# A change to a kernel

A Trainium2 kernel in Tile for eight cores. Each change is traced through the code before it is run; then its result is given, and at the end why.

## The inputs

From the reference program:

~~~python
kernel_name = 'mk_audio_tower_d1_tok_audfeat256_c0a4a2'
~~~

The reference program's inputs, by name, type and shape, before any split over the cores:

~~~text
x: bfloat16 [128, 1000, 16]
L0_tok_W: bfloat16 [256, 256]
L0_tok_b: bfloat16 [256]
L0_tok_gamma: bfloat16 [256]
L0_tok_beta: bfloat16 [256]
L0_attn_Wq: bfloat16 [256, 256]
L0_attn_bq: bfloat16 [256]
L0_attn_Wk: bfloat16 [256, 256]
L0_attn_bk: bfloat16 [256]
L0_attn_Wv: bfloat16 [256, 256]
L0_attn_bv: bfloat16 [256]
L0_attn_scale: bfloat16 [1]
L0_ffn_router_w1: bfloat16 [256, 128]
L0_ffn_router_b1: bfloat16 [128]
L0_ffn_router_w2: bfloat16 [128, 6]
L0_ffn_router_b2: bfloat16 [6]
L0_ffn_expert_w1: bfloat16 [6, 256, 256]
L0_ffn_expert_b1: bfloat16 [6, 256]
L0_ffn_expert_w2: bfloat16 [6, 256, 256]
L0_ffn_expert_b2: bfloat16 [6, 256]
L0_ffn_expert_w3: bfloat16 [6, 256, 256]
L0_ffn_expert_b3: bfloat16 [6, 256]
~~~

## The kernel

This version passes the check below.

~~~python
from concourse import mybir, bass
from concourse.libnrt import PhysicalAddress, get_dma_mask_from_physical, logical_to_physical_core_id
from concourse.masks import make_identity
BF = mybir.dt.bfloat16
F32 = mybir.dt.float32
ALU = mybir.AluOpType
ACT = mybir.ActivationFunctionType
AX = mybir.AxisListType
T = 124
NB = 16
GB = 4
GS = [2, 2, 4, 4, 2, 2]
D = 256
E = 6
def input_shard_spec():
    return {"x": (("core_a", "core_b", "hbm"), None, None)}
def kernel(tc, ins, outs):
    nc = tc.nc
    out = outs[0]
    V, S, PE, PL = nc.vector, nc.scalar, nc.tensor, nc.gpsimd
    I = {k.replace("L0_", ""): v for k, v in ins.items()}
    with (
        tc.sbuf_pool(name="const", bufs=1) as cp,
        tc.sbuf_pool(name="keep", bufs=1) as kp,
        tc.sbuf_pool(name="work", bufs=4) as wp,
        tc.psum_pool(name="psa", bufs=4) as ppa,
        tc.psum_pool(name="psm", bufs=4) as ppm,
        nc.allow_non_contiguous_dma("small parameter loads"),
    ):
        def ps(shape, dt=F32):
            return ppa.tile(shape, dt, name="pa", tag="pa")
        def pm(shape, dt=F32):
            return ppm.tile(shape, dt, name="pm", tag="pm")
        xin = cp.tile([125, NB, 128], BF, name="xin")
        def load_x(b, n):
            nc.sync.dma_start(out=xin[:, b:b + n, :],
                              in_=ins["x"][b:b + n].rearrange("b (r s) f -> r b (s f)", s=8))
        ident = cp.tile([128, 128], BF, name="ident")
        make_identity(nc, ident[:])
        cen = cp.tile([128, 2, 256], BF, name="cen")
        V.memset(cen[:], -1.0 / D)
        for c in range(2):
            V.tensor_scalar(cen[:, c, 128 * c:128 * c + 128], ident[:], -1.0 / D, None, ALU.add)
        def load(name, src, shape, eng=None):
            t = cp.tile(shape, BF, name=name)
            (eng or nc.sync).dma_start(out=t[:], in_=src)
            return t
        def wload(name, key, eng):
            return load(name, I[key].rearrange("(c p) i -> p c i", p=128), [128, 2, 256], eng)
        Wn = wload("Wn", "tok_W", nc.sync)
        Wq = wload("Wq", "attn_Wq", nc.scalar)
        load_x(0, 2)
        Wk = wload("Wk", "attn_Wk", nc.scalar)
        braw = load("braw", I["tok_b"][:].unsqueeze(0), [1, 256])
        Wv = wload("Wv", "attn_Wv", nc.scalar)
        gam = load("gam", I["tok_gamma"][:].partition_broadcast(T), [T, 256])
        scl = load("scl", I["attn_scale"][:].partition_broadcast(128), [128, 1], nc.gpsimd)
        bet = load("bet", I["tok_beta"][:].partition_broadcast(T), [T, 256])
        rows = cp.tile([27, 128], BF, name="rows")
        nc.gpsimd.dma_start(out=rows[24:26], in_=I["attn_bq"].rearrange("(c p) -> c p", p=128))
        load_x(2, 2)
        nc.gpsimd.dma_start(out=rows[26:27], in_=I["ffn_router_b1"][:].unsqueeze(0))
        bvb = load("bvb", I["attn_bv"][:].partition_broadcast(T), [T, 256])
        nc.gpsimd.dma_start(out=rows[0:12], in_=I["ffn_expert_b1"].rearrange("e (c p) -> (e c) p", p=128))
        load_x(4, 4)
        nc.gpsimd.dma_start(out=rows[12:24], in_=I["ffn_expert_b2"].rearrange("e (c p) -> (e c) p", p=128))
        rw1 = load("rw1", I["ffn_router_w1"].rearrange("(c p) i -> p c i", p=128), [128, 2, 128])
        rw2 = load("rw2", I["ffn_router_w2"][:, :], [128, E])
        rb2 = load("rb2", I["ffn_router_b2"][:].partition_broadcast(T), [T, E])
        W1 = load("W1", I["ffn_expert_w1"].rearrange("e (c p) i -> p (e c) i", p=128), [128, E * 2, 256])
        W2 = load("W2", I["ffn_expert_w2"].rearrange("e (c p) i -> p (e c) i", p=128), [128, E * 2, 256])
        b3z = cp.tile([128, GB, 256], BF, name="b3z")
        PL.memset(b3z[:], 0.0)
        for b in range(GB):
            nc.sync.dma_start(out=b3z[32 * b:32 * b + E, b], in_=I["ffn_expert_b3"][:, :])
        W3 = load("W3", I["ffn_expert_w3"].rearrange("e (c p) i -> p (e c) i", p=128), [128, E * 2, 256])
        load_x(8, 4)
        load_x(12, 4)
        ones = cp.tile([128, 128], BF, name="ones")
        V.memset(ones[:], 1.0)
        bz = cp.tile([128, 256], BF, name="bz")
        V.memset(bz[:], 0.0)
        eps = cp.tile([128, GB], F32, name="eps")
        V.memset(eps[:], 1e-5)
        nhalf = cp.tile([128, GB], F32, name="nhalf")
        V.memset(nhalf[:], -0.5)
        iot = cp.tile([T, E], F32, name="iot")
        for e in range(E):
            PL.memset(iot[:, e:e + 1], float(E - e))
        wz = [cp.tile([T, GB, 32], BF, name=f"wz{i}") for i in range(2)]
        for i in range(2):
            PL.memset(wz[i][:], 0.0)
        WT = cp.tile([128, 2, 256], BF, name="WT")
        pw = [ps([128, 256]) for _ in range(2)]
        for k in range(2):
            for c in range(2):
                PE.matmul(pw[k][:], Wn[:, c, k * 128:(k + 1) * 128], cen[:, c], start=(c == 0), stop=(c == 1))
        V.tensor_copy(WT[:, 0], pw[0][:])
        S.copy(WT[:, 1], pw[1][:])
        bsum = cp.tile([1, 1], F32, name="bsum")
        V.reduce_sum(bsum[:], braw[:], axis=AX.X)
        V.tensor_scalar(bsum[:], bsum[:], 1.0 / D, None, ALU.mult)
        V.tensor_scalar(bz[0:1, :], braw[:], bsum[:], None, ALU.subtract)
        xT = cp.tile([128, NB, 125], BF, name="xT")
        h2 = kp.tile([T, NB, 256], BF, name="h2")
        NG = len(GS)
        GO = [sum(GS[:i]) for i in range(NG)]
        res = [kp.tile([T, n, 256], BF, name=f"res{j}") for j, n in enumerate(GS)]
        every = [kp.tile([T, 8, n, 256], BF, name=f"every{j}") for j, n in enumerate(GS)]
        wts = [kp.tile([T, n, E], F32, name=f"wts{j}") for j, n in enumerate(GS)]
        group_of = [(g, (b - GO[g]) // 2) for g in range(NG) for b in range(GO[g], GO[g] + GS[g], 2)]
        C = {}
        def prep_attn():
            pv = ps([128, 2, 256], BF)
            for k in range(2):
                for c in range(2):
                    PE.transpose(pv[:, k, c * 128:(c + 1) * 128], Wv[:, c, k * 128:(k + 1) * 128], ident[:])
            WvT = cp.tile([128, 2, 256], BF, name="WvT")
            V.tensor_copy(WvT[:], pv[:])
            rsc = cp.tile([128, 1], F32, name="rsc")
            PL.tensor_copy(rsc[:], scl[:])
            V.reciprocal(rsc[:], rsc[:])
            pa = ps([128, 2, 256])
            for m in range(2):
                for k in range(2):
                    PE.matmul(pa[:, m], Wq[:, k, m * 128:(m + 1) * 128], Wk[:, k], start=(k == 0), stop=(k == 1))
            Am = cp.tile([128, 2, 256], BF, name="Am")
            S.activation(Am[:], pa[:], ACT.Copy, scale=rsc[:])
            pr = ps([128, 27], BF)
            PE.transpose(pr[:], rows[:], ident[:27, :27])
            cols = cp.tile([128, 27], F32, name="cols")
            V.tensor_copy(cols[:], pr[:])
            bq = cp.tile([128, 2], BF, name="bq")
            V.tensor_copy(bq[:], pr[:, 24:26])
            pc = ps([128, 2])
            for m in range(2):
                for k in range(2):
                    PE.matmul(pc[:, m:m + 1], Wk[:, k, m * 128:(m + 1) * 128], bq[:, k:k + 1], start=(k == 0), stop=(k == 1))
            cb = cp.tile([128, 2], F32, name="cb")
            V.tensor_scalar(cb[:], pc[:], rsc[:], None, ALU.mult)
            C.update(WvT=WvT, Am=Am, cols=cols, cb=cb)
        def rstd(dst, src, scale=1.0):
            PL.tensor_scalar(dst, src, scale, 1e-5, ALU.mult, ALU.add)
            PL.tensor_tensor(dst, dst, nhalf[:T, 0:2], ALU.pow)
        def stats(src, nm):
            st = wp.tile([T, 2, 6], F32, name="st_" + nm)
            mv = wp.tile([T, 2, 2], F32, name="mv_" + nm)
            for b in range(2):
                V.bn_stats(st[:, b], src[:, b])
                V.bn_aggr(mv[:, b], st[:, b])
            r = wp.tile([T, 2], F32, name="r_" + nm)
            rstd(r[:], mv[:, :, 1])
            return mv, r
        def norm(dst, src, mv, r):
            for b in range(2):
                V.tensor_scalar(dst[:, b], src[:, b], mv[:, b, 0:1], r[:, b:b + 1], ALU.subtract, ALU.mult)
        fTs, Ls = {}, {}
        def phase_a(pr):
            g, hf = group_of[pr]
            b0 = 2 * pr
            if hf == 0:
                fTs[g] = wp.tile([128, 2, GS[g] * T], BF, name=f"fT{GS[g]}", bufs=3)
                Ls[g] = wp.tile([T, GS[g], E], F32, name=f"L{GS[g]}")
            px = ps([128, 2, 126], BF)
            for b in range(2):
                PE.transpose(px[:, b, 0:125], xin[:, b0 + b], ident[:125, :125])
            S.copy(xT[:, b0:b0 + 2], px[:, :, 0:125])
            yield
            py = ps([T, 2, 256])
            ss = wp.tile([T, 2], F32, name="ss")
            sq = wp.tile([T, 256], BF, name="sq")
            for b in range(2):
                PE.matmul(py[:, b], xT[:, b0 + b, 0:T], WT[:, 0], start=True, stop=False)
                PE.matmul(py[:, b], xT[:, b0 + b, 1:T + 1], WT[:, 1], start=False, stop=False)
                PE.matmul(py[:, b], ones[:, 0:T], bz[:], start=False, stop=True)
            for b in range(2):
                S.activation(sq[:], py[:, b], ACT.Square, accum_out=ss[:, b:b + 1])
            r1 = wp.tile([T, 2], F32, name="r1")
            rstd(r1[:], ss[:], 1.0 / D)
            yield
            h = wp.tile([T, 2, 256], BF, name="h")
            for b in range(2):
                V.scalar_tensor_tensor(h[:, b], py[:, b], r1[:, b:b + 1], gam[:], ALU.mult, ALU.mult)
            V.tensor_tensor(h[:], h[:], bet[:].unsqueeze(1).to_broadcast([T, 2, 256]), ALU.add)
            mv, r2 = stats(h, "2")
            if not C:
                prep_attn()
            yield
            xn = wp.tile([T, 2, 256], BF, name="xn")
            norm(xn, h, mv, r2)
            hb = wp.tile([T, 2, 256], BF, name="hb")
            PL.tensor_tensor(hb[:], h[:], bvb[:].unsqueeze(1).to_broadcast([T, 2, 256]), ALU.add)
            yield
            N = 2 * T
            p = ps([128, 2, N], BF)
            for k in range(2):
                for b in range(2):
                    PE.transpose(p[:, k, b * T:(b + 1) * T], xn[:, b, k * 128:(k + 1) * 128], ident[:T, :T])
            xnT = wp.tile([128, 2, N], BF, name="xnT")
            S.copy(xnT[:], p[:])
            yield
            gT = wp.tile([128, 2, N], BF, name="gT")
            p = ps([128, 2, N])
            for m in range(2):
                for k in range(2):
                    PE.matmul(p[:, m], C["Am"][:, k, m * 128:(m + 1) * 128], xnT[:, k], start=(k == 0), stop=(k == 1))
            for m in range(2):
                S.activation(gT[:, m], p[:, m], ACT.Identity, bias=C["cb"][:, m:m + 1])
            vv = wp.tile([T, 2, 256], BF, name="vv")
            p = ps([T, 2, 256])
            for b in range(2):
                for k in range(2):
                    PE.matmul(p[:, b], xnT[:, k, b * T:(b + 1) * T], C["WvT"][:, k], start=(k == 0), stop=(k == 1))
            S.copy(vv[:], p[:])
            yield
            pS = ps([T, 2, T])
            for b in range(2):
                for k in range(2):
                    PE.matmul(pS[:, b], gT[:, k, b * T:(b + 1) * T], xnT[:, k, b * T:(b + 1) * T], start=(k == 0), stop=(k == 1))
            nm = wp.tile([T, 2], F32, name="nm")
            V.tensor_reduce(nm[:], pS[:], AX.X, ALU.max, negate=True)
            P = wp.tile([T, 2, T], BF, name="P")
            rs = wp.tile([T, 2], F32, name="rs")
            for b in range(2):
                S.activation(P[:, b], pS[:, b], ACT.Exp, bias=nm[:, b:b + 1], accum_out=rs[:, b:b + 1])
            yield
            pT = ps([T, 2, T], BF)
            for b in range(2):
                PE.transpose(pT[:, b], P[:, b], ident[:T, :T])
            PT = wp.tile([T, 2, T], BF, name="PT")
            V.tensor_copy(PT[:], pT[:])
            ri = wp.tile([T, 2], F32, name="ri")
            V.reciprocal(ri[:], rs[:])
            yield
            pav = ps([T, 2, 256])
            for b in range(2):
                PE.matmul(pav[:, b], PT[:, b], vv[:, b], start=True, stop=True)
            hh2 = h2[:, b0:b0 + 2]
            for b in range(2):
                V.scalar_tensor_tensor(hh2[:, b], pav[:, b], ri[:, b:b + 1], hb[:, b], ALU.mult, ALU.add)
            mv, r3 = stats(hh2, "3")
            yield
            f = wp.tile([T, 2, 256], BF, name="f")
            norm(f, hh2, mv, r3)
            p = ps([128, 2, N], BF)
            for k in range(2):
                for b in range(2):
                    PE.transpose(p[:, k, b * T:(b + 1) * T], f[:, b, k * 128:(k + 1) * 128], ident[:T, :T])
            fT = fTs[g][:, :, hf * N:(hf + 1) * N]
            S.copy(fT, p[:])
            yield
            p = ps([128, N])
            for k in range(2):
                PE.matmul(p[:], rw1[:, k], fT[:, k], start=(k == 0), stop=(k == 1))
            rh = wp.tile([128, N], BF, name="rh")
            S.activation(rh[:], p[:], ACT.Relu, bias=C["cols"][:, 26:27])
            pl = ps([T, 2, E])
            for b in range(2):
                PE.matmul(pl[:, b], rh[:, b * T:(b + 1) * T], rw2[:], start=True, stop=True)
            V.tensor_tensor(Ls[g][:, 2 * hf:2 * hf + 2], pl[:], rb2[:].unsqueeze(1).to_broadcast([T, 2, E]), ALU.add)
            yield
            if hf == GS[g] // 2 - 1:
                routing(g)
        def routing(g):
            n = GS[g]
            L = Ls[g]
            def sm(nm, *shape):
                return wp.tile([T, *shape], F32, name=f"{nm}_{n}")
            def bc(a):
                return a.unsqueeze(2).to_broadcast([T, n, E])
            def first_max(L, nm):
                m = sm("m" + nm, n)
                V.tensor_reduce(m[:], L[:], AX.X, ALU.max)
                oh = sm("oh" + nm, n, E)
                V.tensor_tensor(oh[:], L[:], bc(m[:]), ALU.is_equal)
                V.tensor_tensor(oh[:], oh[:], iot[:].unsqueeze(1).to_broadcast([T, n, E]), ALU.mult)
                k = sm("k" + nm, n)
                V.tensor_reduce(k[:], oh[:], AX.X, ALU.max)
                V.tensor_tensor(oh[:], oh[:], bc(k[:]), ALU.is_equal)
                return m, oh
            m1, oh1 = first_max(L, "1")
            d = sm("d", n, E)
            V.tensor_tensor(d[:], L[:], bc(m1[:]), ALU.subtract)
            ex = sm("ex", n, E)
            S.activation(ex[:], d[:], ACT.Exp)
            z = sm("z", n)
            V.tensor_reduce(z[:], ex[:], AX.X, ALU.add)
            V.reciprocal(z[:], z[:])
            L2 = sm("L2", n, E)
            V.scalar_tensor_tensor(L2[:], oh1[:], -1e30, d[:], ALU.mult, ALU.add)
            m2, oh2 = first_max(L2, "2")
            p2 = sm("p2", n)
            S.activation(p2[:], m2[:], ACT.Exp)
            V.scalar_tensor_tensor(p2[:], p2[:], -1.0, z[:], ALU.add, ALU.mult)
            S.activation(p2[:], p2[:], ACT.Exp)
            w1 = sm("w1", n)
            V.tensor_scalar(w1[:], p2[:], 1.0, None, ALU.add)
            V.reciprocal(w1[:], w1[:])
            w2 = sm("w2", n)
            V.tensor_tensor(w2[:], p2[:], w1[:], ALU.mult)
            V.tensor_tensor(oh1[:], oh1[:], bc(w1[:]), ALU.mult)
            V.tensor_tensor(oh2[:], oh2[:], bc(w2[:]), ALU.mult)
            V.tensor_tensor(wts[g][:], oh1[:], oh2[:], ALU.add)
            V.tensor_copy(wz[g % 2][:, 0:n, 0:E], wts[g][:])
        def moe(g):
            n = GS[g]
            N = n * T
            fT = fTs[g]
            cols = C["cols"]
            pz = pm([128, T], BF)
            PE.transpose(pz[:], wz[g % 2][:].rearrange("p b e -> p (b e)"), ident[:T, :T])
            wzT = wp.tile([128, T], BF, name="wzT")
            S.copy(wzT[:], pz[:])
            for hf in range(n // 2):
                p0 = pm([T, 2, 256])
                for j in range(2):
                    b = 2 * hf + j
                    PE.matmul(p0[:, j], wzT[:], b3z[:, b], start=True, stop=False)
                    PE.matmul(p0[:, j], ident[:T, :T], h2[:, GO[g] + b], start=False, stop=True)
                S.copy(res[g][:, 2 * hf:2 * hf + 2], p0[:])
            h1s, hhs = {}, {}
            def layer(W, src, off, e, nm):
                dst = wp.tile([128, 2, N], BF, name=f"{nm}_{n}", bufs=3)
                pp2 = pm([128, 2, N]) if n == 2 else None
                pm_ = [pp2[:, m] if n == 2 else pm([128, N])[:] for m in range(2)]
                for m in range(2):
                    for k in range(2):
                        PE.matmul(pm_[m], W[:, 2 * e + k, m * 128:(m + 1) * 128], src[:, k], start=(k == 0), stop=(k == 1))
                for m in range(2):
                    c = off + 2 * e + m
                    S.activation(dst[:, m], pm_[m], ACT.Relu, bias=cols[:, c:c + 1])
                return dst
            def l1(e):
                h1s[e] = layer(W1, fT, 0, e, "h1")
            def l2(e):
                hhs[e] = layer(W2, h1s.pop(e), 12, e, "hh")
            def l3(e):
                hh = hhs.pop(e)
                for hf in range(n // 2):
                    p = pm([T, 2, 256])
                    for j in range(2):
                        b = 2 * hf + j
                        for k in range(2):
                            PE.matmul(p[:, j], hh[:, k, b * T:(b + 1) * T], W3[:, 2 * e + k], start=(k == 0), stop=(k == 1))
                    for j in range(2):
                        b = 2 * hf + j
                        V.scalar_tensor_tensor(res[g][:, b], p[:, j], wts[g][:, b, e:e + 1], res[g][:, b], ALU.mult, ALU.add)
            for s in range(E + 2):
                if s < E:
                    l1(s)
                if 1 <= s <= E:
                    l2(s - 1)
                if s >= 2:
                    l3(s - 2)
                yield
        o_ = out.rearrange("(r b) p d -> p r b d", r=8)
        o = [o_[:, :, GO[g]:GO[g] + GS[g]] for g in range(NG)]
        with tc.collective(replica_groups=[list(range(8))], shared_outs=[e[:] for e in every], sems=NG) as cc:
            def send(gs):
                for arm in tc.SwitchCoreId([mybir.EngineType.Pool, mybir.EngineType.SP], n=512):
                    lg = arm.logical
                    r = lg % 8
                    p0 = logical_to_physical_core_id(lg - r, arm.node_id_4, trn_type="TRN2")
                    pa0 = PhysicalAddress.from_phys(p0, node_id=arm.node_id_4)
                    mask = get_dma_mask_from_physical(arm.pa.phys, p0)
                    for g in gs:
                        if r != 0:
                            cc.remote_dma(every[g][:, r], res[g][:], remote_sem=cc.sems[g], pid=pa0.pnc,
                                          routing_id=arm.pa.rid, dma_engine_mask=mask)
                        else:
                            if g == 0:
                                cc.wait_entry_barrier(synchronizes=[every[0][:]])
                            nc.sync.dma_start(out=o[g][:, 0], in_=res[g][:])
                            cc.wait_inc(cc.sems[g], 3 * 16 + 4 * 8, acquire=[every[g][:]])
                            for r2 in range(1, 8):
                                nc.sync.dma_start(out=o[g][:, r2], in_=every[g][:, r2])
            A_END = [0, 1.5, 2.6, 3.4, 5.6, 7.4, 10, 12.5]
            A_LEN = 4.5
            STAGES = 13
            events = []
            for p, end in enumerate(A_END):
                gen = phase_a(p)
                for i in range(STAGES):
                    events.append((end - A_LEN + A_LEN * i / STAGES, len(events), gen))
            for g in range(NG):
                gen = moe(g)
                for i in range(E + 3):
                    events.append((GO[g] + GS[g] * i / (E + 2), len(events), gen))
            for u, gs in ((9, [0, 1]), (13, [2, 3]), (15, [4]), (17, [5])):
                events.append((u, len(events), gs))
            for u, _, ev in sorted(events):
                if isinstance(ev, list):
                    send(ev)
                else:
                    next(ev, None)
~~~

## The check

Each version is built for the chip and then run in the instruction-level simulator with its race detector on. The run must end, and the outputs must be finite and agree with the reference within bounds. A version can fail by a data race, a semaphore race, a deadlock, NaN or inf, wrong values, a read of memory that it has not written, or a refusal by the build. The simulator fills memory that was never written with NaN and refuses most reads of bytes that still belong to an earlier tile. Tile gives a tile its slot at its first write; tiles of one tag take their slots in the order in which the code first writes them, while other ready work may be reordered; a deadlock over slots is found when the kernel is built. The race detector takes semaphore waits and drains, with what follows from them, as order. Queue order serves between TensorE's matmuls and transposes, except in the row-tile case below; on another engine it does not order a compute instruction's write after an earlier compute instruction's read, whatever the distance. It also counts as data races, when nothing orders them, two engines on one PSUM bank and 32-partition quadrant, reads included; two matmuls from different row tiles of one tiling mode into one bank and quadrant; and two Pool instructions in which different Q7 cores both read or both write the same 16 partitions, the cores being counted from each operand's start partition. A wait on an engine's compute instruction covers its earlier compute instructions. Most reads of SBUF or PSUM bytes last written under another tensor's name are refused, padding included.

## Change 1, to the kernel above

~~~diff
--- before.py
+++ after.py
@@ -69,10 +69,7 @@
         rb2 = load("rb2", I["ffn_router_b2"][:].partition_broadcast(T), [T, E])
         W1 = load("W1", I["ffn_expert_w1"].rearrange("e (c p) i -> p (e c) i", p=128), [128, E * 2, 256])
         W2 = load("W2", I["ffn_expert_w2"].rearrange("e (c p) i -> p (e c) i", p=128), [128, E * 2, 256])
-        b3z = cp.tile([128, GB, 256], BF, name="b3z")
-        PL.memset(b3z[:], 0.0)
-        for b in range(GB):
-            nc.sync.dma_start(out=b3z[32 * b:32 * b + E, b], in_=I["ffn_expert_b3"][:, :])
+        b3b = load("b3b", I["ffn_expert_b3"][:, :].partition_broadcast(T), [T, E, 256])
         W3 = load("W3", I["ffn_expert_w3"].rearrange("e (c p) i -> p (e c) i", p=128), [128, E * 2, 256])
         load_x(8, 4)
         load_x(12, 4)
@@ -87,9 +84,6 @@
         iot = cp.tile([T, E], F32, name="iot")
         for e in range(E):
             PL.memset(iot[:, e:e + 1], float(E - e))
-        wz = [cp.tile([T, GB, 32], BF, name=f"wz{i}") for i in range(2)]
-        for i in range(2):
-            PL.memset(wz[i][:], 0.0)
         WT = cp.tile([128, 2, 256], BF, name="WT")
         pw = [ps([128, 256]) for _ in range(2)]
         for k in range(2):
@@ -301,23 +295,15 @@
             V.tensor_tensor(oh1[:], oh1[:], bc(w1[:]), ALU.mult)
             V.tensor_tensor(oh2[:], oh2[:], bc(w2[:]), ALU.mult)
             V.tensor_tensor(wts[g][:], oh1[:], oh2[:], ALU.add)
-            V.tensor_copy(wz[g % 2][:, 0:n, 0:E], wts[g][:])
+            for b in range(n):
+                for e in range(E):
+                    src = h2[:, GO[g] + b] if e == 0 else res[g][:, b]
+                    PL.scalar_tensor_tensor(res[g][:, b], b3b[:, e], wts[g][:, b, e:e + 1], src, ALU.mult, ALU.add)
         def moe(g):
             n = GS[g]
             N = n * T
             fT = fTs[g]
             cols = C["cols"]
-            pz = pm([128, T], BF)
-            PE.transpose(pz[:], wz[g % 2][:].rearrange("p b e -> p (b e)"), ident[:T, :T])
-            wzT = wp.tile([128, T], BF, name="wzT")
-            S.copy(wzT[:], pz[:])
-            for hf in range(n // 2):
-                p0 = pm([T, 2, 256])
-                for j in range(2):
-                    b = 2 * hf + j
-                    PE.matmul(p0[:, j], wzT[:], b3z[:, b], start=True, stop=False)
-                    PE.matmul(p0[:, j], ident[:T, :T], h2[:, GO[g] + b], start=False, stop=True)
-                S.copy(res[g][:, 2 * hf:2 * hf + 2], p0[:])
             h1s, hhs = {}, {}
             def layer(W, src, off, e, nm):
                 dst = wp.tile([128, 2, N], BF, name=f"{nm}_{n}", bufs=3)
~~~

### Trace

1. Hunks in order.
 - Hunk 1: `b3z` (tile, Pool memset, four DMAs into 32-row blocks) is replaced by `b3b`, a [124, 6, 256] bf16 const tile loaded on sync with `partition_broadcast(T)`.
 - Hunk 2: `wz[0]`, `wz[1]` and their zero memsets go.
 - Hunk 3: in `routing(g)`, the copy into `wz` becomes n·6 `PL.scalar_tensor_tensor` calls that write `res[g][:, b]`. In `moe(g)`, `pz`, `wzT`, the `p0` matmuls and the `S.copy` into `res` go. The psm tag loses 1 + n/2 tiles per group.

2. Leftover names. Does anything still read `b3z`, `wz`, `wzT` or `p0`? Their only readers were the `PE.transpose(pz...)`, the two `p0` matmuls and the two copies, all deleted. `h2`, `ident`, `N`, `fT` and `cols` keep their other users and definitions. The loop variable `src` is local to `routing`, and no later line there needs another value of it.

3. Space. `b3b` takes 6·256·2 = 3072 B per partition. Removed are `b3z` at 4·256·2 = 2048 B, two `wz` of 4·32·2 = 256 B each, and four slots of `wzT` at about 248 B each. That is above 3500 B, so SBUF use shrinks.

4. The load. `I["ffn_expert_b3"][:, :]` is [6, 256], because the old code placed it in `b3z[32*b:32*b+E, b]`, which has that shape. Broadcast over 124 partitions gives [124, 6, 256], equal to the tile. The source repeats, the destination names each element once, and the Trainium skill on DMA allows a source to repeat. Each partition takes contiguous rows, so the descriptor count stays far below 65,535 per engine. The dtype path is the same tensor on the same queue into BF, so no cast is introduced. Every byte later read, `b3b[:, e]` for e = 0..5 on partitions 0–123, is written by this DMA under this name.

5. Order of tracing: is `res[g]` written before its readers are traced? `phase_a` has eleven yields, so `routing` runs on the twelfth `next`, at end − 4.5 + 4.5·11/13 = end − 0.69. Its last pair gives:
 - g=0: end 0, routing at −0.69, `moe(0)` first at 0.
 - g=1: end 1.5, at 0.81, against 2.
 - g=2: end 3.4, at 2.71, against 4.
 - g=3: end 7.4, at 6.71, against 8.
 - g=4: end 10, at 9.31, against 12.
 - g=5: end 12.5, at 11.81, against 14.

 The Pool writes are therefore traced before the first `l3`, which reads and writes `res[g][:, b]`, and Tile gives `l3` a dependency on them. The sends at 9, 13, 15 and 17 come later still.

6. The Pool chain by hand, g=0, b=0. Trip e=0: in0 = `b3b[:, 0]`, scalar = `wts[0][:, 0, 0:1]`, in1 = `h2[:, 0]`, out = `res[0][:, 0]`. Nothing reads `res` unwritten, since e=0 takes `h2`. Trip e=1 reads and rewrites the same 256 columns in place, element for element. Trip e=5 finishes, then b=1 starts from `h2[:, 1]`. For g=2, b=3 reads `h2[:, 7]`, written by pair 3 (b0 = 6), whose `phase_a` is the one calling `routing(2)`. For g=5, b=1 reads `h2[:, 15]`.

7. Does the Pool chain race with itself? The Trainium skill warns that consecutive Pool instructions do not bar different Q7 cores from overlapping. Every operand here starts at partition 0 and spans 124 partitions, so core k stays in 16k..16k+15 for both reads and writes. The e→e+1 read-after-write and the rewrite of bytes just read are tracked as tile accesses, and a wait on trip e covers its reads as well. `rstd` already carries such a dependent in-place pair on Pool.

8. Waits lost with removed blocks. The `S.copy` into `res` used to follow `wts` and `h2` through PE. Now Pool depends directly on `V.tensor_tensor(wts[g][:], ...)`, on the `V.scalar_tensor_tensor(hh2...)` writes and on the DMA, all visible as tile accesses. The `wz[g % 2]` reuse hazard vanishes with its buffer.

9. Slots. The psm tag has fewer allocations and the remaining ones keep their order; `res`, `wts` and `b3b` are bufs=1 tiles with unique names. Could a cycle form through Pool, where `rstd` of later pairs and these calls share one queue? Each call waits only on V results, a DMA and earlier calls of this chain, none of which depends on a later Pool instruction in program order. No slot wait is added.

10. Legality on Pool. All operands lie in SBUF, so the PSUM ban is not met. There are two tensor inputs and a [124, 1] fp32 pointer scalar, all on partition 0. The existing `PL` calls are `tensor_scalar` with immediates, `tensor_tensor`, `tensor_copy` and `memset`; a `scalar_tensor_tensor` there is new. The Trainium skill does not say whether Pool carries that instruction; no stated rule forbids it, and mult and add are ops Pool already executes. This stays the open risk.

11. Values. The old result was h2 + Σ w_e·b3_e, with w rounded to bf16 and one final rounding. The new one uses fp32 w and rounds `res` to bf16 each trip. Only two experts have nonzero weight per token, because `oh1` and `oh2` are one-hot after the `k` comparison. The other four trips add exactly zero and leave the bf16 value unchanged. That is two roundings against one, beside six that `l3` already makes into the same bf16 tile. The index `wts[g][:, b, e:e + 1]` matches the one in `l3`. Finite and close.

12. Weighing. Data flow, tracing order, slots and arithmetic all close. The riskiest new access is the in-place Pool chain on `res[g][:, b]`; it is closed by the e == 0 branch reading `h2`, by identical start partitions, and by Tile's tracking of the same tile. The remaining doubt is a build refusal of `scalar_tensor_tensor` on Pool, which no printed line supports. The forecast is that the version passes, probably with a heavier Pool queue.

Verdict before the run: it passes the check (chance of passing: 69 in 100).

### Result

The version was refused by the build.

~~~text
ValueError: I-516: Engine Pool is invalid for TensorScalarPtr instruction. Must be DVE. A scalar_tensor_tensor runs only on the Vector engine (DVE), and the compiler refuses the program. Use nc.vector.scalar_tensor_tensor
~~~

## Trying a fix

Step 10 named this as its open risk: I-516 rejects the `PL.scalar_tensor_tensor` that writes `res[g][:, b]` in `routing`, because that instruction (`TensorScalarPtr` in the message) must be on DVE. The same fused call must be issued as `V`; all other printed uses of `scalar_tensor_tensor` are already on `V`.

~~~diff
--- before.py
+++ after.py
@@ -299,5 +299,5 @@
                 for e in range(E):
                     src = h2[:, GO[g] + b] if e == 0 else res[g][:, b]
-                    PL.scalar_tensor_tensor(res[g][:, b], b3b[:, e], wts[g][:, b, e:e + 1], src, ALU.mult, ALU.add)
+                    V.scalar_tensor_tensor(res[g][:, b], b3b[:, e], wts[g][:, b, e:e + 1], src, ALU.mult, ALU.add)
         def moe(g):
             n = GS[g]
~~~

The refused instruction moves to the engine that the message requires, in the in-place form that `l3` already uses on `res`. All SBUF operands start at partition 0, and Tile tracks each dependent trip. No tile, slot or semaphore count changes. Vector gains 96 calls over the 16 batches; they wait only on earlier results and the `b3b` load, so no cycle appears. The small remaining risk is a fault that the refusal hid, such as the broadcast load or extra bf16 roundings. Chance of passing: 92 in 100.

The patched version passed the check.

The run confirms that `b3b` and the six-trip sum on `res[g][:, b]` build and pass once the call is on `V`; the patched version was not run on a chip. The patch cures the fault and adds no order beyond the data's own. It gives up the use of Pool for this sum, so the 96 calls share the Vector queue with `l3`. The code shows no other place to mend.

## Why change 1 failed

The deciding rule comes from the build's message: a `scalar_tensor_tensor` runs only on the Vector engine. The message sets no condition on its scalar. The test looks at the instruction and its engine, so shapes, order and data play no part. Before the change, the printed `scalar_tensor_tensor` calls in `phase_a`, `routing` and `l3` were all on `V`, and TensorE with `S.copy` formed the starting value of `res`.

On a chip. The build refuses this version, so no program exists and nothing reaches a chip.

The trace in hindsight. Step 10 went wrong. It noticed that "a `scalar_tensor_tensor` there is new" on Pool, then let it through because "no stated rule forbids it, and mult and add are ops Pool already executes". Support for an ALU op was taken as support for an instruction form. The printed code gave a warning: every `scalar_tensor_tensor` in the passing kernel is issued on `V`, while the printed `PL` calls are `memset`, `tensor_copy`, `tensor_scalar` with immediates and `tensor_tensor`. That pattern suggests the rule without proving it.

Step 12 repeated the error by ranking the in-place chain on `res[g][:, b]` as the riskiest access and saying of a refusal that "no printed line supports" it. The patched version keeps that chain, on `V`, and passes. Step 11 also counts unevenly: it leaves out the zero-weight trips of the new sum but counts all six of `l3`, where the same zero weights leave only two that can round. The values agree all the same. Step 5 counts rightly: `routing` runs on the twelfth `next`, ahead of each `moe(g)`.

To carry over. A `scalar_tensor_tensor` belongs on the Vector engine. When a change moves any other instruction form onto Pool, check that the engine carries that instruction, and not merely its ALU ops. If the passing kernel issues the form only on the Vector engine, treat the Pool call as unproven.
